# A change to a kernel

A Trainium2 kernel in raw Bass. Each change is traced through the code before it is run; then its result is given, and at the end why.

## The kernel

This version passes the check below. Parts that the changes do not touch are left out, as marked.

~~~python
from contextlib import ExitStack
import concourse.bass as bass
from concourse import mybir
F32 = mybir.dt.float32
I32 = mybir.dt.int32
BF16 = mybir.dt.bfloat16
# ... lines 7 to 12 stand in the diff
D = 128
R = 64
NT = -(-N_NODES // P)
NP = NT * P
HALF = NP // 2
TE = 416
NB = NT + 1
G = 8
NS = -(-(TE + NB) // G) * G
REC = 132
NG = TE // G
# ... lines 24 to 33 stand in the diff
        def sb(name, shape, dt=F32):
            return ctx.enter_context(nc.sbuf_tensor(name, shape, dt))
        def sem(name):
            return ctx.enter_context(nc.semaphore(name))
        def dram(name, shape, dt=F32):
# ... lines 39 to 46 stand in the diff
        SIDE = sb("SIDE", [P, NB, D])
        BIG = sb("BIG", [P, U * NP])
        block = [BIG[:, u * NP:(u + 1) * NP] for u in range(U)]
        whole_side = SIDE[:, :, :].rearrange("p j f -> p (j f)")
        whole_res = RES[:, :, :].rearrange("p j f -> p (j f)")
        whole_x2 = X2[:, :, :].rearrange("p j f -> p (j f)")
        iota_i = whole_side[:, 0:NP].bitcast(I32)
        def area(base, at, n, copies, dt=F32):
            v = base[:, at:at + n * copies]
            v = v.bitcast(dt) if dt != F32 else v
            return v.rearrange("p (c n) -> p c n", c=copies)
# ... lines 58 to 80 left out
        gate_bias = sb("gate_bias", [1, 2, 4 * D])
# ... lines 82 to 88 stand in the diff
        W1_l, W1_r = sb("W1_l", [P, 2 * D]), sb("W1_r", [P, 2 * D])
# ... lines 90 to 92 left out
        ident = sb("ident", [P, P])
# ... lines 94 to 104 stand in the diff
        hi_f = sb("hi_f", [P, TE])
        cut = sb("cut", [P, TE])
        meta = sb("meta", [P, TE, 4])
# ... lines 108 to 110 left out
        tiles_i = sb("tiles_i", [P, NB], I32)
        tiles_s = sb("tiles_s", [P, NB], I32)
        tiles_f = sb("tiles_f", [P, NB])
# ... lines 114 to 120 stand in the diff
        bucket_i = sb("bucket_i", [P, NS], I32)
        H = G // 2
        attr = area(BIG, 0, G * P, 2)[0:R]
        pre = area(whole_res, 0, H * P, 2)
        mag = area(whole_res, 2 * H * P, H * P, 2)
        ex = area(whole_res, 4 * H * P, H * P, 2)
        lg = area(whole_x2, 0, H * P, 2)
# ... lines 128 to 141 stand in the diff
        x_s = sb("x_s", [P, D])
# ... lines 143 to 153 left out
        rstd = sb("rstd", [P, NT])
# ... lines 155 to 161 stand in the diff
                made[name] = sem(name)
            return made[name]
        def ge(eng, name, value):
            if not isinstance(value, int) or value > 0:
                eng.wait_ge(s(name), value)
        def rounds(eng, n, step):
# ... lines 168 to 173 stand in the diff
                n[0] = n[0] + 1
                ins.then_inc(s(name), 1)
                eng.wait_ge(s(name), n[0])
            return link
# ... lines 178 to 183 stand in the diff
            sp.dma_start(src_i, a["src"]).then_inc(s("src_in"), 16)
            sp.dma_start(dst_i, a["dst"]).then_inc(s("dst_in"), 16)
            sp.dma_start(dist, a["edge_weight"]).then_inc(s("dist_in"), 16)
            sp.dma_start(cut[:, :], a["edge_weight1"]).then_inc(s("weight_in"), 16)
            sp.dma_start(X[:, :, 0:D], a["x"].rearrange("(j p) f -> p j f", p=P)).then_inc(s("x_in"), 16)
            sp.wait_ge(s("zeros_set"), 1)
            for k in range(G):
                sp.dma_start(records.rearrange("(k p m) f -> k p (m f)", k=G, p=P)[k], zero_rows)\
                  .then_inc(s("records_cleared"), 16)
# ... lines 193 to 198 left out
            sp.wait_ge(s("pos_ready"), 1)
            rounds(sp, NG // 2, load_attr)
            for v in range(2):
# ... lines 202 to 225 stand in the diff
                stream(q)
            sp.wait_ge(s("L1b_x"), NT)
            sp.dma_start(x_rows.rearrange("(j p) f -> p j f", p=P), X[:, :, 0:D]).then_inc(s("x_rows_out"), 16)
# ... lines 229 to 240 left out
            sp.wait_ge(s("L3b_x"), NT)
            last = NT - 1
            sp.dma_start(out[0:last * P, :].rearrange("(j p) f -> p j f", p=P), X[:, 0:last, 0:D])\
              .then_inc(s("out_done"), 16)
            sp.dma_start(out[last * P:N_NODES, :], X[0:N_NODES - last * P, last, 0:D])\
              .then_inc(s("out_done"), 16)
            sp.wait_ge(s("out_done"), 32)
# ... lines 248 to 253 stand in the diff
            pool.affine_select(out=ident[:, :], in_=ident[:, :], compare_op=ALU.not_equal, fill=1.0, base=0,
                               pattern=[[-1, P]], channel_multiplier=1).then_inc(s("ident_set"), 1)
            pool.affine_select(out=before[:, :], in_=before[:, :], compare_op=ALU.is_ge, fill=0.0, base=-1,
                               pattern=[[1, P]], channel_multiplier=-1).then_inc(s("before_set"), 1)
            pool.wait_ge(s("records_cleared"), 16 * G)
# ... lines 259 to 294 left out
        def _(act):
            weights = [
# ... lines 297 to 302 left out
                (aw1[:, :], a["aw1"]), (ab1[:, :], a["ab1"]), (aw2[:, :], a["aw2"]), (ab2[:, :], a["ab2"]),
# ... lines 304 to 309 stand in the diff
            act.wait_ge(s("dist_clamped"), 1)
            act.activation(dist, picked, ACT.Sin, scale=-PI / CUTOFF, bias=half_pi[:, :]).then_inc(s("cosine"), 1)
            act.wait_ge(s("weights_in"), 16 * len(weights))
            nc.scalar.preload_act_table_set(EXP_AND_LN)
            def filter_functions(o):
                for m in range(4):
# ... lines 316 to 321 left out
                    act.wait_ge(s("ex_ready"), c + 1)
# ... lines 323 to 354 stand in the diff
                act.activation(row_s[0:1, :], bank[3][0:1, 2 * D:3 * D], ACT.Copy).then_inc(s("L0_turned_out"), 1)
                act.wait_ge(s("L0_h"), i + 1)
                act.activation(h_s[:, 0:D], bank[4][:, 0:D], ACT.Identity, bias=b_lin[:, :]).then_inc(s("L0_h_out"), 1)
                act.activation(h_s[:, D:2 * D], bank[4][:, D:2 * D], ACT.Copy).then_inc(s("L0_h_out"), 1)
            each_tile(l0)
            norm("L0")
            def l1(layer):
                def step(i):
                    act.wait_ge(s(f"{layer}_turned"), i + 1)
                    act.activation(t_s[:, :], bank[3][:, 0:3 * D], ACT.Copy).then_inc(s(f"{layer}_turned_out"), 1)
                    act.activation(row_s[:, :], bank[3][0:2, 3 * D:4 * D], ACT.Copy)\
                       .then_inc(s(f"{layer}_turned_out"), 1)
                    act.wait_ge(s(f"{layer}_agg"), i + 1)
                    act.activation(h_s[:, 0:D], bank[4][:, 0:D], ACT.Copy).then_inc(s(f"{layer}_agg_out"), 1)
                    act.wait_ge(s(f"{layer}_gates_in"), i + 1)
                    ge(act, layer + ("_res" if layer == "L1b" else "_x"), i)
                    act.activation(gates[:, :], bank[5][:, 0:2 * D], ACT.Sigmoid).then_inc(s(f"{layer}_gates"), 1)
                    act.wait_ge(s(f"{layer}_new_in"), i + 1)
                    act.activation(g_t[:, 2, :], g_t[:, 1, :], ACT.Tanh).then_inc(s(f"{layer}_new"), 1)
                return step
            each_tile(l1("L1a"))
            each_tile(l1("L1b"))
# ... lines 377 to 400 left out
        def _(dve):
            link = steps(dve, "dve_setup")
            dve.memset(zero_rows, 0.0).then_inc(s("zeros_set"), 1)
            for to, value in ((ones[:, :], 1.0), (ones_t[:, :], 1.0), (eps_t[:, :], EPS), (half_pi[:, :], PI / 2),
                              (half[:, :], 0.5), (X[:, :, D:D + 1], 1.0), (meta[:, :, 3:4], 0.0), (pos[:, :], 0.0)):
                dve.memset(to, value).then_inc(s("consts_set"), 1)
            dve.wait_ge(s("consts_set"), 8)
# ... lines 408 to 415 stand in the diff
                link(dve.tensor_scalar(hot, hi_f[:, :], iota_bucket[:, bass.ds(b, 1)], None, ALU.is_equal))
                link(dve.tensor_tensor_scan(scan, ones_t[:, :], hot, 0.0, ALU.mult, ALU.add))
# ... lines 418 to 436 left out
            link(dve.tensor_copy(tiles_f[:, :], tiles_s[:, :]))
# ... lines 438 to 447 stand in the diff
                    pos[:, :], onehot_all[:, bass.ds(b, 1), :].rearrange("p o t -> p (o t)"),
                    shift[:, bass.ds(b, 1)], pos[:, :], ALU.mult, ALU.add))
            dve.tensor_copy(pos_i[:, :], pos[:, :]).then_inc(s("pos_ready"), 1)
# ... lines 451 to 456 stand in the diff
                dve.tensor_tensor(rec[:, v, w * H:(w + 1) * H, 0:D],
                                  bank[2 + w].rearrange("p (k f) -> p k f", k=H),
                                  cut[:, bass.ds(c * H, H)].unsqueeze(2).to_broadcast([P, H, D]),
                                  ALU.mult).then_inc(s("rec_filter"), 1)
            def filter_vectors(o):
                for m in range(4):
                    c, w, v = 4 * o + m, m % 2, m // 2
                    dve.wait_ge(s("pre_ready"), c + 1)
# ... lines 465 to 474 stand in the diff
                    dve.scalar_tensor_tensor(soft[:, w, :], pre[:, w, :], 0.0, lg[:, w, :], ALU.max, ALU.add)\
# ... lines 476 to 535 stand in the diff
                        i = U * o + u
                        dve.tensor_scalar(tile_of(X, i), tile_of(RES, i), mean[:, bass.ds(i, 1)],
# ... lines 538 to 567 left out
            each_tile("L0", l0)
            def l1(layer, x, final):
                def step(i, sums):
                    link = steps(dve, f"{layer}_steps", (6 if final else 5) * i)
                    link(dve.tensor_copy(x_s[:, :], tile_of(x, i)))
                    link(dve.tensor_scalar(dx[:, :], tile_of(x, i), deg_w[:, bass.ds(i, 1), 1], None, ALU.mult))
                    link(dve.tensor_copy(dcol[:, 0:2], deg_w[:, bass.ds(i, 1), :].rearrange("p o c -> p (o c)")))
                    dve.tensor_copy(y_s[:, :], sums[:, 0:D]).then_inc(s(f"{layer}_taken"), 1)
                    dve.wait_ge(s(f"{layer}_gates"), i + 1)
                    dve.tensor_tensor(g_t[:, 0, :], gates[:, 0:D], bank[5][:, 3 * D:4 * D], ALU.mult)\
                       .then_inc(s(f"{layer}_gated"), 1)
                    dve.wait_ge(s(f"{layer}_gated"), i + 1)
                    dve.tensor_tensor(g_t[:, 1, :], g_t[:, 0, :], bank[5][:, 2 * D:3 * D], ALU.add)\
                       .then_inc(s(f"{layer}_new_in"), 1)
                    dve.wait_ge(s(f"{layer}_new"), i + 1)
                    link(dve.tensor_tensor(g_t[:, 3, :], tile_of(x, i), g_t[:, 2, :], ALU.subtract))
                    link(dve.tensor_tensor(g_t[:, 4, :], gates[:, D:2 * D], g_t[:, 3, :], ALU.mult))
                    if final:
                        link(dve.tensor_tensor(g_t[:, 3, :], g_t[:, 2, :], g_t[:, 4, :], ALU.add))
                        dve.tensor_tensor(tile_of(RES, i), tile_of(X, i), g_t[:, 3, :], ALU.add)\
                           .then_inc(s(f"{layer}_res"), 1)
                    else:
                        dve.tensor_tensor(tile_of(X2, i), g_t[:, 2, :], g_t[:, 4, :], ALU.add)\
                           .then_inc(s(f"{layer}_x"), 1)
# ... lines 592 to 594 left out
            each_tile("L1b", l1("L1b", X2, True))
# ... lines 596 to 650 left out
            def l3b(i, sums):
# ... lines 652 to 654 left out
                dve.tensor_tensor(tile_of(RES, i), y_s[:, :], tile_of(X, i), ALU.add).then_inc(s("L3b_res"), 1)
            each_tile("L3b", l3b)
        @blk.tensor
        def _(pe):
            pe.wait_ge(s("consts_set"), 8)
            pe.wait_ge(s("before_set"), 1)
            pe.wait_ge(s("ident_set"), 1)
            pe.wait_ge(s("counts_ready"), 1)
# ... lines 663 to 675 stand in the diff
                last.then_inc(s("filter_done"), 1)
            def filters(o):
                for m in range(4):
# ... lines 679 to 681 left out
                    ge(pe, "pre_ready", c - 1)
                    pe.matmul(bank[w], fw1[:, :], attr[:, v, w * H * P:(w + 1) * H * P], start=True, stop=True)\
# ... lines 684 to 719 stand in the diff
                def five(o):
                    for u in range(U):
                        i = U * o + u
                        pe.wait_ge(s(f"block_in{u}"), 16 * (q * NO + o + 1))
                        ge(pe, f"{layer}_taken", i - 1)
                        for k in range(len(stages) + 1):
                            for j in range(cuts[k], cuts[k + 1]):
                                last = pe.matmul(bank[u % 3][:, 0:width], block[u][:, j * P:(j + 1) * P],
                                                 x[:, j, 0:width], start=(j == 0), stop=(j == NT - 1),
                                                 skip_group_check=True)
# ... lines 730 to 757 left out
            def l1(layer, t, x):
                def turn(i):
                    pe.wait_ge(s(f"{layer}_taken"), i + 1)
                    pe.transpose(bank[3][:, 0:D], y_s[:, :], ident[:, :])
                    pe.transpose(bank[3][:, D:2 * D], dx[:, :], ident[:, :])
                    pe.transpose(bank[3][:, 2 * D:3 * D], x_s[:, :], ident[:, :])
                    pe.transpose(bank[3][0:2, 3 * D:4 * D], dcol[:, 0:2], ident[:, :]).then_inc(s(f"{layer}_turned"), 1)
# ... lines 765 to 770 left out
                def gate(i):
# ... lines 772 to 774 left out
                    pe.matmul(b5[:, 0:3 * D], h_s[:, 0:D], W_ih[:, t, :], start=True, stop=False,
                              skip_group_check=True)
                    pe.matmul(b5[:, 0:2 * D], xt, W_hh[:, t, 0:2 * D], start=False, stop=False, skip_group_check=True)
                    pe.matmul(b5[:, 3 * D:4 * D], xt, W_hh[:, t, 2 * D:3 * D], start=False, stop=False,
                              skip_group_check=True)
# ... lines 780 to 798 left out
            def l2(o):
# ... lines 800 to 810 left out
                for u in range(U):
                    to = flat[:, 4 * 512 + u * D:4 * 512 + (u + 1) * D]
                    pe.matmul(to, asp[:, u * D:(u + 1) * D], aw2[:, :], start=True, stop=False)
                    last = pe.matmul(to, ones[0:1, :], ab2[:, :], start=False, stop=True)
# ... lines 815 to 820 left out
            def l3_hidden(i):
                pe.wait_ge(s("L3a_turned_out"), i + 1)
                for c in range(2):
                    pe.matmul(bank[4][:, c * D:(c + 1) * D], W1_l[:, c * D:(c + 1) * D], t_s[:, 0:D],
                              start=True, stop=False)
                    last = pe.matmul(bank[4][:, c * D:(c + 1) * D], W1_r[:, c * D:(c + 1) * D], t_s[:, D:2 * D],
# ... lines 827 to 839 left out
def kernel(x, src, dst, edge_attr_64, edge_weight, edge_weight1, L0_gnn_W_lin, L0_gnn_b_lin, L0_gnn_W_msg,
# ... lines 841 to 856 left out
    laid = {
# ... lines 858 to 863 left out
        "wc_b": np.stack([msg_w[:, :, 2 * D], np.asarray(L1_gnn_msg_b)]),
# ... lines 865 to 871 stand in the diff
        "b2": np.concatenate([np.zeros_like(ab2), np.asarray(L3_gnn_b2).reshape(1, D)], axis=1),
# ... lines 873 to 883 left out
~~~

## The check

Each version is built for the chip and then run in the instruction-level simulator with its race detector on. The run must end, and the outputs must be finite and agree with the reference within bounds. A version can fail by a data race, a semaphore race, a deadlock, NaN or inf, wrong values, a read of memory that it has not written, or a refusal by the build. The simulator fills memory that was never written with NaN and refuses most reads of bytes that still belong to an earlier tile.

## Change 1, to the kernel above

~~~diff
--- before.py
+++ after.py
@@ -7,6 +7,7 @@
 F16 = mybir.dt.float16
 ALU = mybir.AluOpType
 ACT = mybir.ActivationFunctionType
+AX = mybir.AxisListType
 P = 128
 N_NODES = 3125
 N_EDGES = 53125
@@ -24,10 +25,19 @@
 SG = NS // G
 U = 5
 NO = NT // U
+CT = 4
+CW = CT * P
+NC = -(-NT // CT)
+KT = 4
+TT = NS // KT
+NPAIR = NC * NS
+RING = 4
+N_WEIGHTS = 26
 EPS = 1e-5
 PI = 3.141592653589793
 CUTOFF = 5.0
 EXP_AND_LN = "natural_log_exp_and_others"
+assert TT <= P and NS <= CW and CW <= 512 and HALF <= 2048
 assert P * TE >= N_EDGES and NO * U == NT and NG % 2 == 0 and SG % 2 == 0
 def build(nc, a, out):
     with ExitStack() as ctx:
@@ -39,8 +49,8 @@
             return nc.dram_tensor(name, shape, dt, kind="Internal").ap()
         records = dram("records", (NS * P, REC))
         x_rows = dram("x_rows", (NP, D))
-        by_source = dram("by_source", (NT, P, NP))
-        by_dest = dram("by_dest", (NT, P, NP))
+        by_source = dram("by_source", (NT, P, NC * CW))
+        by_dest = dram("by_dest", (NC * CT, P, NP))
         X = sb("X", [P, NT, REC])
         X2 = sb("X2", [P, NT, REC])
         RES = sb("RES", [P, NT, D])
@@ -82,7 +92,9 @@
         fw1 = sb("fw1", [R, D])
         fb1 = sb("fb1", [P, 1])
         fw2 = sb("fw2", [P, D])
-        fb2 = sb("fb2", [1, G // 2 * D])
+        fb2 = sb("fb2", [3, G // 2 * D])
+        fb2_parts = sb("fb2_parts", [3, G // 2 * D], BF16)
+        ones16 = sb("ones16", [3, P], BF16)
         aw1, aw2 = sb("aw1", [P, D]), sb("aw2", [P, D])
         ab1 = sb("ab1", [P, 1])
         ab2 = sb("ab2", [1, D])
@@ -94,11 +106,12 @@
         before = sb("before", [P, P])
         ones = sb("ones", [P, P])
         ones_t = sb("ones_t", [P, TE])
-        iota_node = sb("iota_node", [P, NP], F16)
+        iota_local = sb("iota_local", [P, CW], F16)
+        tile_at_i = sb("tile_at_i", [P, KT], I32)
+        tile_at = sb("tile_at", [P, KT])
         iota_one = sb("iota_one", [P, P])
         iota_one16 = sb("iota_one16", [P, P], BF16)
         iota_bucket = sb("iota_bucket", [P, 32])
-        iota_slot = BIG[:, 4 * NP + 2 * NS:4 * NP + 3 * NS]
         eps_t = sb("eps_t", [P, 1])
         half_pi = sb("half_pi", [P, 1])
         half = sb("half", [P, 1])
@@ -114,7 +127,6 @@
         tiles_n = sb("tiles_n", [P, NB])
         ends = sb("ends", [P, NB])
         starts = sb("starts", [P, NB])
-        starts_i = sb("starts_i", [P, NB], I32)
         shift0 = sb("shift0", [P, NB])
         shift = sb("shift", [P, NB])
         bucket_of = sb("bucket_of", [P, NS])
@@ -128,14 +140,46 @@
         soft = area(whole_x2, 2 * H * P, H * P, 2)
         rec = sb("rec", [P, 2, G, REC])
         idx = sb("idx", [P, 2, G], I32)
+        w_part = sb("w_part", [P, TE, 4], BF16)
+        w_rest = area(BIG, 2 * G * P, TE, 2)
+        row_in = area(BIG, 4 * G * P, H * P // 2, 2, BF16).rearrange("p c (k n) -> p c k n", k=H)
+        bucket_in = area(BIG, 5 * G * P, H * NB // 2, 2, BF16).rearrange("p c (k b) -> p c k b", k=H)
+        w_in = area(BIG, 6 * G * P, H * 3 * NB // 2, 2, BF16).rearrange("p c (k w b) -> p c k w b", k=H, w=3)
+        fb2_rest = area(BIG, 7 * G * P, H * D, 2)[0:3]
+        fb2_three = area(BIG, 8 * G * P, H * D // 2, 4, BF16)[0:3]
         smeta = sb("smeta", [P, NS, 4])
         col_f = sb("col_f", [P, NS])
         col_i = sb("col_i", [P, NS], I32)
-        w_part = sb("w_part", [P, NS, 4], BF16)
-        w_rest = area(BIG, 4 * NP, NS, 2)
-        row_hot = sb("row_hot", [P, 2, P], BF16)
-        node_hot = area(BIG, 2 * NP, NP // 2, 2, BF16)
-        wsum3 = sb("wsum3", [P, NT, 4])
+        wsum3 = sb("wsum3", [P, NT])
+        row_c, col_c = BIG[:, 6144:6144 + NS], BIG[:, 6144 + NS:6144 + 2 * NS]
+        iota_slot = BIG[:, 6144 + 2 * NS:6144 + 3 * NS]
+        at = 6144 + 3 * NS
+        row_t = area(BIG, at, KT * P // 2, 1, F16)[0:TT, 0, :]
+        col_t = area(BIG, at + KT * P // 2, KT * P // 2, 1, F16)[0:TT, 0, :]
+        col_next, col_valid, beyond = [BIG[0:TT, at + k * KT * P:at + (k + 1) * KT * P] for k in (1, 2, 3)]
+        pair_hot = area(BIG, at + 4 * KT * P, KT * NS // 2, 2, F16)[0:TT].rearrange("p c (k n) -> p c k n", k=KT)
+        many = sb("many", [TT, NC + 1, KT])
+        member = sb("member", [TT, KT, NC + 1])
+        start_hot = sb("start_hot", [TT, KT, NB])
+        first = sb("first", [TT, KT])
+        counted = sb("counted", [TT, KT])
+        below_end = sb("below_end", [TT, KT, NT])
+        members = sb("members", [TT, NC])
+        chunk_ends = sb("chunk_ends", [TT, NC])
+        chunk_starts = sb("chunk_starts", [TT, NC])
+        chunk_starts_i = sb("chunk_starts_i", [TT, NC], I32)
+        rank_a = sb("rank_a", [TT, KT, NC])
+        pair_rank = sb("pair_rank", [TT, KT, NC])
+        bounds_f = sb("bounds_f", [1, NC, NT])
+        bounds = sb("bounds", [1, 1 + NC * NT], I32)
+        pair_row = whole_side[:, 0:NPAIR]
+        pair_col = whole_x2[:, 0:NPAIR]
+        assert NPAIR <= NB * D and NPAIR <= NT * REC and at + 4 * KT * P + KT * NS <= U * NP
+        stripe = area(BIG, 0, CW, U)
+        turned = area(BIG, U * CW, CW, U)
+        node_hot = area(BIG, 2 * U * CW, CW // 2, RING, BF16)
+        row_hot = sb("row_hot", [P, RING, P], BF16)
+        assert 2 * U * CW + RING * CW // 2 <= 6144
         deg_w = sb("deg_w", [P, NT, 2])
         rdeg = sb("rdeg", [P, NT])
         y_s = sb("y_s", [P, D])
@@ -155,7 +199,6 @@
         PS = ctx.enter_context(nc.psum_tensor("PS", [P, 8, 512], F32))
         bank = [PS[:, k, :] for k in range(8)]
         flat = PS[:, :, :].rearrange("p k n -> p (k n)")
-        W_AT = NP
         made = {}
         def s(name):
             if name not in made:
@@ -168,6 +211,13 @@
             step(0)
             with eng.Fori(1, n) as o:
                 step(o)
+        def chunked(eng, step):
+            step(0, 0)
+            with eng.Fori(1, NO) as o:
+                step(0, o)
+            with eng.Fori(1, NC) as c:
+                with eng.Fori(0, NO) as o:
+                    step(c, o)
         def steps(eng, name, base=0):
             n = [base]
             def link(ins):
@@ -178,6 +228,7 @@
         def load(words, engine, low, high):
             return nc.values_load_multi_w_load_instructions(words, (engine,), min_val=low, max_val=high)[1]
         blk = ctx.enter_context(nc.Block())
+        NORMED = ("L0", "L1b", "L2", "L3b")
         DENSE = ("L0", "L1a", "L1b", "L3a", "L3b")
         @blk.sync
         def _(sp):
@@ -202,24 +253,27 @@
                 sp.wait_ge(s(f"scattered{v}"), 16 * TE // 2)
             sp.dma_start(smeta[:, :, :], records.rearrange("(t p) f -> p t f", p=P)[:, :, D:REC])\
               .then_inc(s("smeta_in"), 16)
-            with sp.Fori(0, NO) as o:
+            def store(c, o):
                 for u in range(U):
                     i = U * o + u
-                    sp.wait_ge(s("stripe_out"), 2 * i + 2)
-                    sp.dma_start(by_dest[:, :, bass.ds(i * P, P)].rearrange("j p n -> p j n"),
-                                 block[0].rearrange("p (j n) -> p j n", n=P)).then_inc(s("stripe_stored"), 16)
-                    sp.wait_ge(s("turned_out"), 2 * i + 2)
-                    sp.dma_start(by_source[bass.ds(i, 1)].rearrange("o p n -> p (o n)"),
-                                 block[1]).then_inc(s("turned_stored"), 16)
-            sp.wait_ge(s("stripe_stored"), 16 * NT)
-            sp.wait_ge(s("turned_stored"), 16 * NT)
+                    k = NT * c + i
+                    sp.wait_ge(s("stripe_out"), k + 1)
+                    sp.dma_start(by_dest[bass.ds(c * CT, CT), :, bass.ds(i * P, P)].rearrange("j p n -> p j n"),
+                                 stripe[:, u, :].rearrange("p (j n) -> p j n", n=P)).then_inc(s(f"stripe_stored{u}"), 16)
+                    sp.wait_ge(s("turned_out"), k + 1)
+                    sp.dma_start(by_source[bass.ds(i, 1), :, bass.ds(c * CW, CW)].rearrange("o p n -> p (o n)"),
+                                 turned[:, u, :]).then_inc(s(f"turned_stored{u}"), 16)
+            chunked(sp, store)
+            for u in range(U):
+                sp.wait_ge(s(f"stripe_stored{u}"), 16 * NC * NO)
+                sp.wait_ge(s(f"turned_stored{u}"), 16 * NC * NO)
             def stream(q):
                 source = by_dest if DENSE[q].startswith("L3") else by_source
                 def load_blocks(o):
                     for u in range(U):
                         i = U * o + u
                         ge(sp, "tile_sums", q * NT + i + 1 - U)
-                        sp.dma_start(block[u], source[bass.ds(i, 1)].rearrange("o p n -> p (o n)"))\
+                        sp.dma_start(block[u], source[bass.ds(i, 1), :, 0:NP].rearrange("o p n -> p (o n)"))\
                           .then_inc(s(f"block_in{u}"), 16)
                 rounds(sp, NO, load_blocks)
             for q in range(3):
@@ -248,6 +302,7 @@
         @blk.gpsimd
         def _(pool):
             pool.iota(iota_i, [[1, NP]], base=-HALF, channel_multiplier=0).then_inc(s("iota_set"), 1)
+            pool.iota(tile_at_i[:, :], [[TT, KT]], base=0, channel_multiplier=1).then_inc(s("iota_set"), 1)
             pool.memset(ident[:, :], 0.0).then_inc(s("pool_filled"), 1)
             pool.memset(before[:, :], 1.0).then_inc(s("pool_filled"), 1)
             pool.wait_ge(s("pool_filled"), 2)
@@ -304,6 +359,7 @@
                 (W1_l[:, :], a["W1_l"]), (W1_r[:, :], a["W1_r"]), (b1[:, :], a["b1"]),
                 (W2[:, :, :], a["W2"]), (b2[:, :], a["b2"]),
             ]
+            assert len(weights) == N_WEIGHTS
             for to, of in weights:
                 act.dma_start(to, of).then_inc(s("weights_in"), 16)
             act.wait_ge(s("consts_set"), 8)
@@ -323,32 +379,37 @@
                     act.activation(lg[:, w, :], ex[:, w, :], ACT.Ln, scale=0.5, bias=half[:, :])\
                        .then_inc(s("lg_ready"), 1)
             rounds(act, NG // 2, filter_functions)
-            act.wait_ge(s("starts_ready"), 1)
-            def stripes(o):
+            act.wait_ge(s("bounds_ready"), 1)
+            begins = load(chunk_starts_i[0:1, :], mybir.EngineType.Activation, 0, NPAIR - NS)
+            for c in range(NC):
+                act.wait_ge(s("pairs_listed"), c + 1)
+                ge(act, "pair_rows_out", c)
+                act.activation(pair_row[:, bass.ds(begins[c], NS)], bank[4 + 2 * (c % 2)][:, 0:NS], ACT.Copy)\
+                   .then_inc(s("pair_rows_out"), 1)
+            def out_turned(c, o, u):
+                k = NT * c + U * o + u
+                ge(act, f"turned_stored{u}", 16 * (NO * c + o))
+                act.wait_ge(s("turned"), k + 1)
+                act.activation(turned[:, u, :], bank[U + u % 3], ACT.Copy).then_inc(s("turned_out"), 1)
+            def stripes(c, o):
+                ends_at = load(bounds[0:1, bass.ds(NT * c + U * o + 1, U)], mybir.EngineType.Activation, 1, NPAIR)
                 for u in range(U):
-                    i = U * o + u
-                    end = act.value_load(starts_i[0:1, bass.ds(i + 1, 1)], min_val=1, max_val=NS)
-                    ge(act, "stripe_stored", 16 * i)
-                    ge(act, "turned", i)
-                    act.wait_ge(s("hot_used"), end)
-                    act.activation(block[0][:, 0:4 * 512], flat[:, 0:4 * 512], ACT.Copy).then_inc(s("stripe_out"), 1)
-                    act.activation(block[0][:, 4 * 512:NP], flat[:, 4 * 512:NP], ACT.Copy).then_inc(s("stripe_out"), 1)
-                    act.activation(wsum3[:, bass.ds(i, 1), 0:3].rearrange("p o c -> p (o c)"),
-                                   flat[:, W_AT:W_AT + 3], ACT.Copy).then_inc(s("wsum_out"), 1)
-                    ge(act, "turned_stored", 16 * i)
-                    act.wait_ge(s("turned"), i + 1)
-                    act.activation(block[1][:, 0:4 * 512], flat[:, 0:4 * 512], ACT.Copy).then_inc(s("turned_out"), 1)
-                    act.activation(block[1][:, 4 * 512:NP], flat[:, 4 * 512:NP], ACT.Copy).then_inc(s("turned_out"), 1)
-            rounds(act, NO, stripes)
+                    ge(act, f"stripe_stored{u}", 16 * (NO * c + o))
+                    act.wait_ge(s("hot_used"), ends_at[u])
+                    act.activation(stripe[:, u, :], bank[u], ACT.Copy).then_inc(s("stripe_out"), 1)
+                    if u:
+                        out_turned(c, o, u - 1)
+                out_turned(c, o, U - 1)
+            chunked(act, stripes)
             def each_tile(step):
                 def five(o):
                     for u in range(U):
                         step(U * o + u)
                 rounds(act, NO, five)
             def norm(layer):
-                act.wait_ge(s(f"{layer}_var"), 1)
+                act.wait_ge(s("norm_var"), NORMED.index(layer) + 1)
                 act.activation(std[:, :], var[:, 3, :], ACT.Sqrt, scale=0.25, bias=eps_t[:, :])\
-                   .then_inc(s(f"{layer}_std"), 1)
+                   .then_inc(s("norm_std"), 1)
             def l0(i):
                 act.wait_ge(s("L0_turned"), i + 1)
                 act.activation(t_s[:, 0:2 * D], bank[3][:, 0:2 * D], ACT.Copy).then_inc(s("L0_turned_out"), 1)
@@ -408,8 +469,12 @@
             dve.wait_ge(s("src_in"), 16)
             link(dve.tensor_scalar(hi_i, src_i, 7, None, ALU.arith_shift_right))
             link(dve.tensor_copy(hi_f[:, :], hi_i))
-            dve.wait_ge(s("iota_set"), 1)
+            dve.wait_ge(s("iota_set"), 2)
             link(dve.tensor_copy(iota_bucket[:, :], iota_i[:, HALF:HALF + 32]))
+            link(dve.tensor_copy(iota_local[:, :], iota_i[:, HALF:HALF + CW]))
+            link(dve.tensor_copy(iota_one[:, :], iota_i[:, HALF + 1:HALF + 1 + P]))
+            link(dve.tensor_copy(iota_one16[:, :], iota_i[:, HALF + 1:HALF + 1 + P]))
+            link(dve.tensor_copy(tile_at[:, :], tile_at_i[:, :]))
             def rank(b):
                 link = steps(dve, "rank_steps", 5 * b)
                 hot = onehot_all[:, bass.ds(b, 1), :].rearrange("p o t -> p (o t)")
@@ -438,10 +503,9 @@
             link(dve.tensor_scalar(tiles_n[:, :], tiles_f[:, :], 1.0, None, ALU.max))
             link(dve.tensor_tensor_scan(ends[:, :], ones_t[:, 0:NB], tiles_n[:, :], 0.0, ALU.mult, ALU.add))
             link(dve.tensor_tensor(starts[:, :], ends[:, :], tiles_n[:, :], ALU.subtract))
-            link(dve.tensor_copy(starts_i[:, :], starts[:, :]))
             link(dve.tensor_scalar(shift0[:, :], starts[:, :], float(P), -1.0, ALU.mult, ALU.add))
-            link(dve.tensor_tensor(shift[:, :], bank[0][:, 0:NB], shift0[:, :], ALU.add))
-            dve.tensor_copy(starts_i[:, :], starts[:, :]).then_inc(s("starts_ready"), 1)
+            dve.tensor_tensor(shift[:, :], bank[0][:, 0:NB], shift0[:, :], ALU.add).then_inc(s("starts_ready"), 1)
+            dve.wait_ge(s("starts_ready"), 1)
             with dve.Fori(0, NB) as b:
                 link_b = steps(dve, "pos_steps", b)
                 link_b(dve.scalar_tensor_tensor(
@@ -451,6 +515,24 @@
             dve.wait_ge(s("cosine"), 1)
             link(dve.tensor_scalar(scan, dist, 1.0, 0.5, ALU.add, ALU.mult))
             link(dve.tensor_tensor(cut[:, :], scan, inside, ALU.mult))
+            dve.wait_ge(s("records_cleared"), 16 * G)
+            link(dve.tensor_copy(w_part[:, :, 0], meta[:, :, 2]))
+            link(dve.tensor_tensor(w_rest[:, 0, :], meta[:, :, 2], w_part[:, :, 0], ALU.subtract))
+            link(dve.tensor_copy(w_part[:, :, 1], w_rest[:, 0, :]))
+            link(dve.tensor_tensor(w_rest[:, 1, :], w_rest[:, 0, :], w_part[:, :, 1], ALU.subtract))
+            link(dve.tensor_copy(w_part[:, :, 2], w_rest[:, 1, :]))
+            dve.wait_ge(s("weights_in"), 16 * N_WEIGHTS)
+            dve.wait_ge(s("ident_set"), 1)
+            link(dve.memset(ones16[:, :], 1.0))
+            link(dve.tensor_copy(fb2_three[:, 0, :], fb2[:, :]))
+            link(dve.tensor_tensor(fb2_rest[:, 0, :], fb2[:, :], fb2_three[:, 0, :], ALU.subtract))
+            link(dve.tensor_copy(fb2_three[:, 1, :], fb2_rest[:, 0, :]))
+            link(dve.tensor_tensor(fb2_rest[:, 1, :], fb2_rest[:, 0, :], fb2_three[:, 1, :], ALU.subtract))
+            link(dve.tensor_scalar(fb2_three[:, 2, :], fb2_three[:, 0, :], ident[0:3, 0:1], None, ALU.mult))
+            link(dve.scalar_tensor_tensor(fb2_three[:, 3, :], fb2_three[:, 1, :], ident[0:3, 1:2], fb2_three[:, 2, :],
+                                          ALU.mult, ALU.add))
+            dve.scalar_tensor_tensor(fb2_parts[:, :], fb2_rest[:, 1, :], ident[0:3, 2:3], fb2_three[:, 3, :],
+                                     ALU.mult, ALU.add).then_inc(s("bias_parts"), 1)
             def scale_filter(c, m):
                 w, v = m % 2, m // 2
                 dve.wait_ge(s("filter_done"), c + 1)
@@ -465,10 +547,22 @@
                     ge(dve, "ex_ready", c - 1)
                     dve.scalar_tensor_tensor(mag[:, w, :], pre[:, w, :], -1.0, pre[:, w, :], ALU.mult, ALU.min)\
                        .then_inc(s("mag_ready"), 1)
+                    ge(dve, "weights_summed", c - 1)
+                    dve.tensor_tensor(row_in[:, w, :, :], iota_one16[:, :].unsqueeze(1).to_broadcast([P, H, P]),
+                                      meta[:, bass.ds(c * H, H), 0:1].to_broadcast([P, H, P]), ALU.is_equal)\
+                       .then_inc(s("weights_placed"), 1)
+                    dve.tensor_tensor(bucket_in[:, w, :, :], iota_bucket[:, 0:NB].unsqueeze(1).to_broadcast([P, H, NB]),
+                                      hi_f[:, bass.ds(c * H, H)].unsqueeze(2).to_broadcast([P, H, NB]), ALU.is_equal)\
+                       .then_inc(s("buckets_in"), 1)
                     if m or not isinstance(o, int):
                         scale_filter(c - 1, (m - 1) % 4)
+                    dve.wait_ge(s("buckets_in"), c + 1)
+                    dve.tensor_tensor(w_in[:, w, :, :, :], bucket_in[:, w, :, :].unsqueeze(2).to_broadcast([P, H, 3, NB]),
+                                      w_part[:, bass.ds(c * H, H), 0:3].unsqueeze(3).to_broadcast([P, H, 3, NB]),
+                                      ALU.mult).then_inc(s("weights_placed"), 1)
                     if w == 0:
                         ge(dve, f"scattered{v}", o * (16 * G))
+                        dve.sem_inc(s("dve_turns"), 1)
                         dve.tensor_copy(rec[:, v, :, D:REC], meta[:, bass.ds(c * H, G), :]).then_inc(s("rec_data"), 1)
                     dve.wait_ge(s("lg_ready"), c + 1)
                     ge(dve, "filter_done", c - 1)
@@ -476,60 +570,104 @@
                        .then_inc(s("soft_ready"), 1)
             rounds(dve, NG // 2, filter_vectors)
             scale_filter(2 * NG - 1, 3)
-            link(dve.tensor_copy(iota_node[:, :], iota_i))
-            link(dve.tensor_copy(iota_one[:, :], iota_i[:, HALF + 1:HALF + 1 + P]))
-            link(dve.tensor_copy(iota_one16[:, :], iota_i[:, HALF + 1:HALF + 1 + P]))
+            dve.wait_ge(s("weights_summed"), 2 * NG)
+            link(dve.tensor_copy(deg_w[:, :, 0], bank[4][:, 0:NT]))
+            link(dve.tensor_tensor(wsum3[:, :], deg_w[:, :, 0], bank[4][:, NB:NB + NT], ALU.add))
+            link(dve.tensor_tensor(deg_w[:, :, 0], wsum3[:, :], bank[4][:, 2 * NB:2 * NB + NT], ALU.add))
             link(dve.tensor_copy(iota_slot, iota_i[:, HALF:HALF + NS]))
             link(dve.memset(bucket_of[:, :], 0.0))
             for b in range(NB - 1):
                 link(dve.scalar_tensor_tensor(bucket_of[:, :], iota_slot, ends[:, b:b + 1], bucket_of[:, :],
                                               ALU.is_ge, ALU.add))
             link(dve.tensor_copy(bucket_i[:, :], bucket_of[:, :]))
-            dve.wait_ge(s("weights_in"), 16 * 26)
             for t in range(2):
                 link(dve.tensor_tensor(gate_bias[:, t, 0:2 * D], b_ih[:, t, 0:2 * D], b_hh[:, t, 0:2 * D], ALU.add))
                 link(dve.tensor_copy(gate_bias[:, t, 2 * D:3 * D], b_ih[:, t, 2 * D:3 * D]))
                 link(dve.tensor_copy(gate_bias[:, t, 3 * D:4 * D], b_hh[:, t, 2 * D:3 * D]))
+            for k in range(KT):
+                link(dve.tensor_scalar(start_hot[:, k, :], starts[0:TT, :], tile_at[0:TT, k:k + 1], None, ALU.is_equal))
+                link(dve.tensor_scalar(below_end[:, k, :], ends[0:TT, 0:NT], tile_at[0:TT, k:k + 1], None, ALU.is_gt))
+            link(dve.tensor_reduce(first[:, :], start_hot[:, :, :], AX.X, ALU.max))
+            link(dve.tensor_scalar(counted[:, :], tile_at[0:TT, :], starts[0:TT, NT:NT + 1], None, ALU.is_lt))
+            link(dve.memset(many[:, :, :], 0.0))
             dve.wait_ge(s("smeta_in"), 16)
-            link(dve.tensor_scalar(col_f[:, :], smeta[:, :, 1], -float(HALF), None, ALU.add))
-            link(dve.tensor_copy(w_part[:, :, 0], smeta[:, :, 2]))
-            link(dve.tensor_tensor(w_rest[:, 0, :], smeta[:, :, 2], w_part[:, :, 0], ALU.subtract))
-            link(dve.tensor_copy(w_part[:, :, 1], w_rest[:, 0, :]))
-            link(dve.tensor_tensor(w_rest[:, 1, :], w_rest[:, 0, :], w_part[:, :, 1], ALU.subtract))
-            link(dve.tensor_copy(w_part[:, :, 2], w_rest[:, 1, :]))
+            link(dve.tensor_copy(row_c, smeta[:, :, 0]))
+            dve.tensor_copy(col_c, smeta[:, :, 1]).then_inc(s("slots_split"), 1)
             dve.tensor_copy(col_i[:, :], smeta[:, :, 1]).then_inc(s("slot_tables"), 1)
-            def one_hots(t, r):
-                ge(dve, "hot_used", t - 1)
-                dve.tensor_scalar(node_hot[:, r, :] if isinstance(t, int) else
+            dve.wait_ge(s("slots_turned"), 1)
+            link(dve.tensor_copy(row_t, bank[0][0:TT, :]))
+            link(dve.tensor_scalar(col_t, bank[1][0:TT, :], -float(HALF), None, ALU.add))
+            link(dve.tensor_scalar(col_next, bank[1][0:TT, :], 1.0, None, ALU.add))
+            link(dve.scalar_tensor_tensor(col_valid, row_t, 0.0, col_next, ALU.is_gt, ALU.mult))
+            for c in range(NC):
+                link(dve.tensor_scalar(beyond, col_valid, float(c * CW), None, ALU.is_gt))
+                link(dve.tensor_reduce(many[:, c, :], beyond.rearrange("p (k n) -> p k n", k=KT), AX.X, ALU.add))
+            link(dve.tensor_tensor(member[:, :, 0:NC].rearrange("p k c -> p c k"), many[:, 0:NC, :],
+                                   many[:, 1:NC + 1, :], ALU.is_gt))
+            link(dve.tensor_tensor(member[:, :, 0:NC], member[:, :, 0:NC],
+                                   first[:, :].unsqueeze(2).to_broadcast([TT, KT, NC]), ALU.max))
+            link(dve.tensor_tensor(member[:, :, 0:NC], member[:, :, 0:NC],
+                                   counted[:, :].unsqueeze(2).to_broadcast([TT, KT, NC]), ALU.mult))
+            dve.memset(bounds[:, 0:1], 0).then_inc(s("members_ready"), 1)
+            dve.wait_ge(s("pairs_ranked"), 1)
+            link(dve.tensor_copy(members[:, :], bank[2][0:TT, 32:32 + NC]))
+            link(dve.tensor_tensor_scan(chunk_ends[:, :], ones_t[0:TT, 0:NC], members[:, :], 0.0, ALU.mult, ALU.add))
+            link(dve.tensor_tensor(chunk_starts[:, :], chunk_ends[:, :], members[:, :], ALU.subtract))
+            link(dve.tensor_copy(chunk_starts_i[:, :], chunk_starts[:, :]))
+            link(dve.tensor_tensor(bounds_f[:, :, :], bank[3][0:1, 0:NC * NT].rearrange("p (c i) -> p c i", c=NC),
+                                   chunk_starts[0:1, :].unsqueeze(2).to_broadcast([1, NC, NT]), ALU.add))
+            link(dve.tensor_copy(bounds[:, 1:1 + NC * NT], bounds_f[:, :, :].rearrange("p c i -> p (c i)")))
+            link(dve.scalar_tensor_tensor(rank_a[:, :, :], bank[2][0:TT, 0:32].rearrange("p (k c) -> p k c", k=KT)[:, :, 0:NC],
+                                          1.0, member[:, :, 0:NC], ALU.add, ALU.mult))
+            dve.tensor_scalar(pair_rank[:, :, :], rank_a[:, :, :], -1.0, None, ALU.add).then_inc(s("bounds_ready"), 1)
+            dve.wait_ge(s("bounds_ready"), 1)
+            begins = load(chunk_starts_i[0:1, :], mybir.EngineType.DVE, 0, NPAIR - NS)
+            def pair_cols(c):
+                dve.wait_ge(s("pairs_listed"), c + 1)
+                ge(dve, "pair_cols_out", c)
+                dve.tensor_scalar(pair_col[:, bass.ds(begins[c], NS)], bank[5 + 2 * (c % 2)][:, 0:NS],
+                                  float(HALF - c * CW), None, ALU.add).then_inc(s("pair_cols_out"), 1)
+            for c in range(NC):
+                ge(dve, "pairs_listed", c - 1)
+                for k in range(KT):
+                    dve.tensor_scalar(pair_hot[:, c % 2, k, :], iota_local[0:TT, 0:NS], pair_rank[:, k, c:c + 1], None,
+                                      ALU.is_equal).then_inc(s("pairs_hot"), 1)
+                if c:
+                    pair_cols(c - 1)
+            pair_cols(NC - 1)
+            dve.wait_ge(s("pair_cols_out"), NC)
+            dve.wait_ge(s("pair_rows_out"), NC)
+            def one_hots(q, r):
+                ge(dve, "hot_used", q - (RING - 1))
+                dve.tensor_scalar(node_hot[:, r, :] if isinstance(q, int) else
                                   node_hot[:, bass.ds(r, 1), :].rearrange("p o n -> p (o n)"),
-                                  iota_node[:, :], col_f[:, bass.ds(t, 1)], None, ALU.is_equal)\
+                                  iota_local[:, :], pair_col[:, bass.ds(q, 1)], None, ALU.is_equal)\
                    .then_inc(s("hot_ready"), 1)
-                dve.tensor_scalar(row_hot[:, r, :] if isinstance(t, int) else
+                dve.tensor_scalar(row_hot[:, r, :] if isinstance(q, int) else
                                   row_hot[:, bass.ds(r, 1), :].rearrange("p o n -> p (o n)"),
-                                  iota_one16[:, :], smeta[:, bass.ds(t, 1), 0], None, ALU.is_equal)\
+                                  iota_one16[:, :], pair_row[:, bass.ds(q, 1)], None, ALU.is_equal)\
                    .then_inc(s("hot_ready"), 1)
-            one_hots(0, 0)
-            one_hots(1, 1)
-            used_tiles = dve.value_load(starts_i[0:1, NT:NT + 1], min_val=NT, max_val=NS)
-            with dve.Fori(2, used_tiles) as t:
-                one_hots(t, t % 2)
-            dve.wait_ge(s("wsum_out"), NT)
-            link(dve.tensor_tensor(wsum3[:, :, 3], wsum3[:, :, 0], wsum3[:, :, 1], ALU.add))
-            link(dve.tensor_tensor(deg_w[:, :, 0], wsum3[:, :, 3], wsum3[:, :, 2], ALU.add))
+            for q in range(RING):
+                one_hots(q, q)
+            all_pairs = load(bounds[0:1, NC * NT:NC * NT + 1], mybir.EngineType.DVE, NC * NT, NPAIR)[0]
+            with dve.Fori(RING, all_pairs) as q:
+                one_hots(q, q % RING)
+            dve.wait_ge(s("stripe_out"), NC * NT)
             def tile_of(T, i):
                 return T[:, bass.ds(i, 1), 0:D].rearrange("p o f -> p (o f)")
             def statistics(i):
                 return dve.bn_stats(stats[:, bass.ds(i, 1), :].rearrange("p o f -> p (o f)"), tile_of(RES, i))
             def norm(layer):
-                link = steps(dve, f"{layer}_norm")
+                n = NORMED.index(layer)
+                link = steps(dve, "norm_steps", 6 * n)
                 link(dve.tensor_tensor(var[:, 0, :], stats[:, :, 1], stats[:, :, 4], ALU.subtract))
                 link(dve.tensor_tensor(var[:, 1, :], var[:, 0, :], var[:, 0, :], ALU.mult))
                 link(dve.tensor_tensor(var[:, 2, :], stats[:, :, 2], stats[:, :, 5], ALU.add))
                 dve.scalar_tensor_tensor(var[:, 3, :], var[:, 2, :], 4.0 / D, var[:, 1, :], ALU.mult, ALU.add)\
-                   .then_inc(s(f"{layer}_var"), 1)
+                   .then_inc(s("norm_var"), 1)
                 link(dve.tensor_tensor(var[:, 0, :], stats[:, :, 1], stats[:, :, 4], ALU.add))
                 link(dve.tensor_scalar(mean[:, :], var[:, 0, :], 0.5, None, ALU.mult))
-                dve.wait_ge(s(f"{layer}_std"), 1)
+                dve.wait_ge(s("norm_std"), n + 1)
                 link(dve.reciprocal(rstd[:, :], std[:, :]))
                 with dve.Fori(0, NO) as o:
                     for u in range(U):
@@ -663,13 +801,14 @@
             pe.matmul(bank[0][:, 0:NB], before[:, :], counts[:, :], start=True, stop=True)
             pe.matmul(bank[0][:, 32:32 + NB], ones[:, :], counts[:, :], start=True, stop=True)\
               .then_inc(s("ranks_before"), 1)
-            pe.wait_ge(s("weights_in"), 16 * 26)
+            pe.wait_ge(s("weights_in"), 16 * N_WEIGHTS)
+            pe.wait_ge(s("bias_parts"), 1)
             pe.wait_ge(s("starts_ready"), 1)
             def second(c, m):
                 w = m % 2
                 pe.wait_ge(s("soft_ready"), c + 1)
                 ge(pe, "rec_filter", c - 1)
-                pe.matmul(bank[2 + w], ones[0:1, :], fb2[:, :], start=True, stop=False)
+                pe.matmul(bank[2 + w], ones16[:, :], fb2_parts[:, :], start=True, stop=False)
                 for k in range(H):
                     last = pe.matmul(bank[2 + w][:, k * D:(k + 1) * D], soft[:, w, k * P:(k + 1) * P], fw2[:, :],
                                      start=False, stop=(k == H - 1))
@@ -684,36 +823,73 @@
                       .then_inc(s("hidden_done"), 1)
                     if m or not isinstance(o, int):
                         second(c - 1, (m - 1) % 4)
+                    pe.wait_ge(s("weights_placed"), 2 * c + 2)
+                    for k in range(H):
+                        last = pe.matmul(bank[4][:, 0:3 * NB], row_in[:, w, k, :],
+                                         w_in[:, w, k, :, :].rearrange("p w b -> p (w b)"),
+                                         start=(isinstance(c, int) and c == 0 and k == 0), stop=True,
+                                         skip_group_check=True)
+                    last.then_inc(s("weights_summed"), 1)
             rounds(pe, NG // 2, filters)
             second(2 * NG - 1, 3)
             pe.wait_ge(s("rec_filter"), 2 * NG)
-            stripe_cuts = [(k * 512, min(512, NP - k * 512)) for k in range(-(-NP // 512))]
-            def count(t, first):
-                r = t % 2
-                pe.wait_ge(s("hot_ready"), 2 * t + 2)
-                for at, n in stripe_cuts:
-                    pe.matmul(flat[:, at:at + n], row_hot[:, bass.ds(r, 1), :].rearrange("p o n -> p (o n)"),
-                              node_hot[:, bass.ds(r, 1), at:at + n].rearrange("p o n -> p (o n)"),
-                              start=first, stop=True, skip_group_check=True)
-                pe.matmul(flat[:, W_AT:W_AT + 3], row_hot[:, bass.ds(r, 1), :].rearrange("p o n -> p (o n)"),
-                          w_part[:, bass.ds(t, 1), 0:3].rearrange("p o c -> p (o c)"),
-                          start=False, stop=True, skip_group_check=True).then_inc(s("hot_used"), 1)
-            def buckets(o):
+            pe.wait_ge(s("slots_split"), 1)
+            for k in range(KT):
+                pe.transpose(bank[0][0:TT, k * P:(k + 1) * P], row_c[:, k * TT:(k + 1) * TT], ident[:, :])
+                last = pe.transpose(bank[1][0:TT, k * P:(k + 1) * P], col_c[:, k * TT:(k + 1) * TT], ident[:, :])
+            last.then_inc(s("slots_turned"), 1)
+            pe.wait_ge(s("members_ready"), 1)
+            for k in range(KT):
+                for before_k in range(k):
+                    pe.matmul(bank[2][0:TT, 8 * k:8 * k + NC], ones[0:TT, 0:TT], member[:, before_k, 0:NC],
+                              start=(before_k == 0), stop=False)
+                pe.matmul(bank[2][0:TT, 8 * k:8 * k + NC], before[0:TT, 0:TT], member[:, k, 0:NC],
+                          start=(k == 0), stop=True)
+            for k in range(KT):
+                pe.matmul(bank[2][0:TT, 32:32 + NC], ones[0:TT, 0:TT], member[:, k, 0:NC],
+                          start=(k == 0), stop=(k == KT - 1))
+            for c in range(NC):
+                for k in range(KT):
+                    last = pe.matmul(bank[3][0:1, c * NT:(c + 1) * NT], member[:, k, c:c + 1], below_end[:, k, :],
+                                     start=(k == 0), stop=(k == KT - 1))
+            last.then_inc(s("pairs_ranked"), 1)
+            for c in range(NC):
+                pe.wait_ge(s("pairs_hot"), KT * (c + 1))
+                ge(pe, "pair_rows_out", c - 1)
+                ge(pe, "pair_cols_out", c - 1)
+                for of, to in ((row_t, bank[4 + 2 * (c % 2)]), (col_t, bank[5 + 2 * (c % 2)])):
+                    for k in range(KT):
+                        last = pe.matmul(to[:, 0:NS], of[:, k * P:(k + 1) * P], pair_hot[:, c % 2, k, :],
+                                         start=(k == 0), stop=(k == KT - 1))
+                last.then_inc(s("pairs_listed"), 1)
+            pe.wait_ge(s("pair_rows_out"), NC)
+            pe.wait_ge(s("pair_cols_out"), NC)
+            def count(q, u, starting):
+                r = q % RING
+                pe.wait_ge(s("hot_ready"), 2 * q + 2)
+                pe.matmul(bank[u], row_hot[:, bass.ds(r, 1), :].rearrange("p o n -> p (o n)"),
+                          node_hot[:, bass.ds(r, 1), :].rearrange("p o n -> p (o n)"),
+                          start=starting, stop=True, skip_group_check=True).then_inc(s("hot_used"), 1)
+            def turn(c, o, u):
+                k = NT * c + U * o + u
+                pe.wait_ge(s("stripe_out"), k + 1)
+                ge(pe, "turned_out", k - 1)
+                for j in range(CT):
+                    last = pe.transpose(bank[U + u % 3][:, j * P:(j + 1) * P], stripe[:, u, j * P:(j + 1) * P],
+                                        ident[:, :])
+                last.then_inc(s("turned"), 1)
+            def buckets(c, o):
+                cuts = load(bounds[0:1, bass.ds(NT * c + U * o, U + 1)], mybir.EngineType.PE, 0, NPAIR)
                 for u in range(U):
-                    i = U * o + u
-                    start = pe.value_load(starts_i[0:1, bass.ds(i, 1)], min_val=0, max_val=NS - 1)
-                    end = pe.value_load(starts_i[0:1, bass.ds(i + 1, 1)], min_val=1, max_val=NS)
-                    ge(pe, "turned_out", 2 * i)
-                    count(start, True)
-                    with pe.Fori(start + 1, end) as t:
-                        count(t, False)
-                    pe.wait_ge(s("stripe_out"), 2 * i + 2)
-                    pe.wait_ge(s("wsum_out"), i + 1)
-                    for j in range(NT):
-                        last = pe.transpose(flat[:, j * P:(j + 1) * P], block[0][:, j * P:(j + 1) * P], ident[:, :])
-                    last.then_inc(s("turned"), 1)
-            rounds(pe, NO, buckets)
-            pe.wait_ge(s("turned_out"), 2 * NT)
+                    ge(pe, "stripe_out", NT * c + U * (o - 1) + u + 1)
+                    count(cuts[u], u, True)
+                    with pe.Fori(cuts[u] + 1, cuts[u + 1]) as q:
+                        count(q, u, False)
+                    if u:
+                        turn(c, o, u - 1)
+                turn(c, o, U - 1)
+            chunked(pe, buckets)
+            pe.wait_ge(s("turned_out"), NC * NT)
             def dense(q, x, width, stages):
                 layer = DENSE[q]
                 cuts = [NT * k // (len(stages) + 1) for k in range(len(stages) + 2)]
@@ -865,7 +1041,7 @@
         "W_ih": np.asarray(L1_gnn_gru_Wih).transpose(2, 0, 1), "W_hh": np.asarray(L1_gnn_gru_Whh).transpose(2, 0, 1),
         "b_ih": np.asarray(L1_gnn_gru_bih)[None], "b_hh": np.asarray(L1_gnn_gru_bhh)[None],
         "fw1": L2_gnn_fw1, "fb1": col(L2_gnn_fb1), "fw2": L2_gnn_fw2,
-        "fb2": np.tile(np.asarray(L2_gnn_fb2), G // 2)[None],
+        "fb2": np.tile(np.asarray(L2_gnn_fb2), (3, G // 2)),
         "aw1": L2_gnn_aw1, "ab1": col(L2_gnn_ab1), "aw2": L2_gnn_aw2, "ab2": ab2,
         "W1_l": L3_gnn_W1_l, "W1_r": L3_gnn_W1_r, "b1": col(L3_gnn_b1, 2),
         "W2": np.concatenate([halves(L3_gnn_W2_l), halves(L3_gnn_W2_r)], axis=2),
~~~

### Trace

1. Hunks in order.
 - Constants: CT=4, CW=512, NC=ceil(25/4)=7, KT=4, TT=NS/4, NPAIR=7·NS, RING=4. N_NODES=3125 gives NT=25, NP=3200, HALF=1600, NB=26, NS=ceil(442/8)·8=448, TT=112, NPAIR=3136.
 - DRAM: by_source (25,128,3584), by_dest (28,128,3200).
 - SBUF: fb2 becomes 3 rows; fb2_parts, ones16, iota_local, tile_at and pair tables are new; starts_i, iota_node, the old node_hot are removed; many views alias BIG, SIDE, X2.
 - sync: per-u stripe and turned stores. gpsimd: a second iota on iota_set.
 - act: pair_row copies, stripes, shared norm_var/norm_std.
 - dve: weight parts, bias parts, bucket_in/w_in, pair ranking, one_hots over pairs.
 - pe: weight sums in bank 4, slot transposes, ranks, pair lists, count and turn.
 - host: fb2 tiled to (3, 4·D).

2. Layout of BIG (5·3200=16000 words). In the filter phase: attr 0–2047 (2·G·P, 64 partitions); w_rest at 2048, 2·416=832, to 2880; row_in at 4096, 2·(4·128/2=256)=512, to 4608; bucket_in at 5120, 2·52=104; w_in at 6144, 2·156=312, to 6456; fb2_rest at 7168, 1024, to 8192; fb2_three at 8192, 4·256=1024, to 9216. None of these overlap each other. The pair phase: row_c 6144–6592, col_c to 7040, iota_slot to 7488, at=7488; row_t 7488–7744; col_t 7744–8000; col_next at 8000, col_valid 8512, beyond 9024–9536; pair_hot at 9536, 2·(4·448/2=896)=1792, to 11328. The assertion `at + 4*KT*P + KT*NS` = 7488+2048+1792=11328 holds. Stripe 0–2560, turned 2560–5120, node_hot 5120 plus 4·256=1024, to 6144. The assertion holds with equality.

3. Do early tenants of BIG collide? Edge inputs and onehot_all sit in left-out lines, and scan/dist/picked also live there or elsewhere. `dve.wait_ge(s("records_cleared"), 16 * G)` precedes w_rest, which orders it after zero_rows is read. The attr loads wait on pos_ready, incremented before the cosine part. Whether zero_rows or dist occupies 4096 onward is hidden, but w_rest and fb2_rest follow the last use of scan/inside in `cut` on DVE with link. Nothing printed contradicts it. ACT's write of dist is awaited by `cosine`. The old kernel's wait on records_cleared by DVE being new suggests zero_rows lies there, and this wait closes it.

4. w_part [P,TE,4] BF16 is written in columns 0..2 and read 0:3. meta column 2 (weight) is in left-out lines; the old path copied meta into rec and read smeta column 2, so the same column is valid per edge. row_in compares iota_one16 (bf16 1..128, exact) with meta column 0, `row+1`, since the old row_hot compared smeta column 0 with iota_one16. Padding edges: smeta column 0 zero for empty slots. For padded edge positions (53248−53125=123) the old kernel scattered meta too; their source bucket is presumably 25 (NB−1, dropped), since weight read takes 0:NT. That is the role of NB=NT+1. hi_f is src>>7, unless overwritten; hi_f is written once in printed lines and `rank` reads it.

5. Weight sum in bank 4: out columns 0:78 = 3·26. bank[4][:,0:NT], NB:NB+NT, 2NB:2NB+NT are the three parts. start only at c==0,k==0, where o is int 0 in `rounds` step(0); m=0 gives c=0. Later matmuls accumulate: bits were cleared over the bank by the first then set by it over all 78 columns. Are other matmuls in bank 4 during filters? hidden uses bank[w], second uses bank[2+w]; none. Counts `weights_placed`: two per c (row_in, w_in), so `2*c+2`. Could the wait be met by a different increment? Both come in order from DVE: row_in(c+1) comes after w_in(c), on the same queue. 2c+2 needs 2c+2 increments, so both of c. Fine. Reuse: `ge(dve, "weights_summed", c - 1)` before row_in slot w of c: c−2's sum is done at value c−1. bucket_in(w) at c is read by w_in at c−2 on the same engine; w_in(c−2) completion: weights_summed ≥ c−1 implies PE saw weights_placed 2(c−2)+2. Closed.

6. Deadlock in filters? DVE at c: mag, row_in, bucket_in, then scale_filter(c−1) waits filter_done c, then w_in. PE at c: hidden(c), second(c−1) → soft_ready(c), which DVE produced at the end of c−1; then weights_placed 2c+2. DVE's scale_filter(c−1) needs second(c−1), which PE emits before waiting on weights_placed; no cycle. hidden(c) waits pre_ready c−1. DVE's pre_ready(c) precedes all of it. `dve.sem_inc(s("dve_turns"), 1)` has no waiter in the printed lines.

7. The bias: `fb2_three[:,2]` = hi·ident[:,0], [3]=mid·ident[:,1]+[2], parts=rest·ident[:,2]+[3]. Row 0 carries hi, row 1 mid, row 2 the last part. ones16 [3,128] by fb2_parts [3,512] gives hi+mid+lo. The second matmul in bank 2+w is fp32 while the first is bf16; each matmul's operands match. All start at partition 0. bias_parts is awaited by PE before. fb2 load: weights_in 16·26 with the assertion. ident_set is awaited. memset to ones16 is bf16. DVE needs weights_in and no ACT dependency loops: ACT's cosine comes before its weights wait.

8. PE waits bias_parts, then starts_ready; DVE starts_ready needs bank[0] ranks issued before. No cycle. `shift` overlap with DVE reading bank 0 while PE hidden writes: PE waits starts_ready, fired by the shift instruction. The old order had this too.

9. deg_w sum: reading bank 4 after weights_summed 2·NG=104; two tensor_tensor with one PSUM input each. Then PE writes banks 4–7 in pair lists, only after pairs_hot from DVE, later in DVE order, with link waits. iota_slot 7040–7488 overlays fb2_rest, long consumed. row_c/col_c overlay w_in 6144–6456: PE finished (weights_summed).

10. iota_i lies in SIDE (first 3200 words); pair_row is SIDE 0:3136. iota_slot copied earlier by DVE with link; ACT writes pair_row after bounds_ready. SIDE as zero_rows or onehot_all elsewhere: DVE is past. X2 as pair_col: lg and soft live there; PE's soft read ended before rec_filter 104, DVE waited through filter_done. lg by ACT consumed. pair_col size 3136 ≤ 3300. Does X2 need a ones column 128 later? Only X's is set; L1a writes X2 0:D.

11. Slots: row_c[:, k·112:(k+1)·112] transposes into bank[0][0:112, k·128...]. fp32, legal. bank 0/1 were last read by DVE/ACT pre evacuation; rec_filter 104 implies all. Then tile t = k·112+partition; tile_at = iota pattern [[112,4]], channel multiplier 1: consistent. row_t in F16: 0..128 exact. col_t = col−1600, −1600..1600, exact in f16 below 2048. Empty slots have column 0 if zeros; row 0.

12. col_valid = (row>0)·(col+1). `many[c]` counts col+1 > 512c, i.e. col ≥ 512c. member = many[c]>many[c+1], with column NC zero from the memset. Bucket's first tile is member of every chunk; counted = tile < starts[NT], excluding the junk bucket. `first` also flags start_hot for bucket 25 but counted zeroes it. tiles_n max 1 gives distinct starts. tensor_reduce outputs fp32. The write of member through a rearranged view [p c k] is a strided 3-D pattern; legal. many[:,c,:] for c up to NC−1.

13. Ranks: PE bank[2][0:112, 8k:8k+7] is the prefix count over earlier tiles: ones over earlier k plus `before` (strict: j<p). Groups in one bank run sequentially, each finishing before the next start, so clearing bits is harmless. Zero region clears bits only. Columns 32..39 hold totals. below_end [tile, i] = ends[i] > tile; bank[3] sum = members of c in tiles before end of bucket i: cumulative count. bounds[1+c·25+i] = chunk_start + cumulative. 7·25=175 ≤ 512. starts of `first` over TT rows: starts[0:TT] equal on all partitions given ones-matmul counts.

14. pair_rank=(rank+1)·member−1: −1 for non-members. pair_hot[tile, n] = n==rank. Matmul row_t[112, 128]ᵀ × pair_hot[112, 448] gives [slot-lane, pair]: rows. Sizes: members per chunk ≤ NS. The row_t partition is the tile, column is p: `rearrange("(t p) f -> p t f")` transposed; correct. pair lists write at begins[c] width 448: overwritten tails are junk past the count, then next chunk covers them. WAW order: each engine writes pair_row in order, on one engine; ACT writes c then c+1 overlap in queue. Ordered for each by program order only; the next line waits `ge(act, "pair_rows_out", c)`, closing it; likewise pair_cols_out.

15. pair_col value: col−1600+1600−512c = col−512c, in one_hots against iota_local 0..511 f16. Outside values do not match; zeros in empty slots have row 0, no match in 1..128. Scalars fp32 from SIDE/X2 beside f16 streams are legal. The tail after the last chunk is unread: all_pairs is the end bound.

16. pairs_hot: DVE waits `pairs_listed` c−1 before refilling slot c%2; PE waits 4(c+1). PE bank reuse waits pair_rows_out c−1. Bank 4 at c=0: ACT reads bank 4/6, DVE 5/7. PE at c=1 writes 6,7. No shared bank.

17. Main loop. Count(q): hot_ready 2q+2; one_hots waits hot_used q−3: slot q−4 is released at value q−3. Stripe waits: PE `ge(stripe_out, 25c+5(o−1)+u+1)` frees bank u. At c=0,o=0 the value ≤0 is skipped; at c=1, o=0 register gives 21+u, right. In Fori(0,NO) values are expressions; with c=1 positive. ACT: `stripe_stored{u}` 16(5c+o), before overwrite of stripe u, and PE's transposing of stripe u: is it finished? ACT in round o+1 writes stripe u after out_turned(o,U−1), which waited turned for all of round o. Closed. turned banks 5+u%3: u=0..4 → 5,6,7,5,6; next round u=0 → 5. `turned_out` k−1 awaited before turn k: bank of k−3 or k−2 (u=4 is 6, next u=1 is 6 at distance 2; u=3 is 5, next u=0 distance 2) needs turned_out ≥ k−1. Exactly covered.

18. Deadlock: PE count u, turn u−1 needs stripe_out u−1; ACT waits hot_used end(u) before stripe u, then out_turned(u−1). PE count(u) precedes turn(u−1). No cycle. Turn 4 needs turned_out of 2 done by ACT before stripe 4 is complete? turned_out(k−1=3rd) arrives at ACT after stripe u=3. Fine. Is hot_used end exact? Bounds are monotonic, each ≥1 pair since first tile is a member. cuts[u] index NT·c+U·o+u is consistent. Loaded U+1 words: bounds[0..175].

19. Loads: ACT reads chunk_starts_i/bounds after bounds_ready; DVE after it; PE reads bounds without a bounds wait but after pairs_listed chain from pairs_hot, issued after DVE's bounds_ready wait. Closed. NP=3200 read of by_source 0:NP in 3584. by_dest rows 25..27 zeros, written, unread; by_dest [c·4, 4] max 28. block loads overwrite BIG after stores: sync waits both. But node_hot, 5120–6144, and pair tables in BIG are finished? Stripe stores imply all counts done.

20. Shared norm semaphores: norm_steps base 6n; links in norm before the loop: tt, tt, tt, ts-add, ts-mean, reciprocal = 3+2+1 = 6. NORMED count 4 matches. norm_var, norm_std one each. X and RES: RES held pre/mag/ex; L0 uses later. DVE `stripe_out` NC·NT wait precedes SIDE and X2 reuse; the last one_hots read is DVE's own.

21. SBUF growth: removed iota_node 6400 B, old row_hot/w_part/starts_i roughly 4 KiB; added iota_local 1024, w_part 3328, fb2_parts 1024, row_hot 1024, small tables about 416+448·... many 128, member 128, start_hot 416, below_end 400, bounds 704+700, ranks 224 and so on. Net is a shrink.

22. No fault was reached. The riskiest new access is the stripe/turned ring on BIG and PSUM banks, closed by `ge(pe, "turned_out", k - 1)` and `ge(act, f"stripe_stored{u}", ...)`. Residual doubt lies in left-out layout lines and multi-word loads. Forecast: it passes.

Verdict before the run: it passes the check (chance of passing: 77 in 100).

### Result

The version passed the check.

## Why change 1 passed

A near version failed with a data race:

~~~text
RaceCondition: Single-core race (core 0)
WRITE(BIG) without proper synchronization with prior op READ(BIG) that updates records_cleared to 128, but this WRITE only waited on records_cleared >= 0. The prior op is SDMA packets on HWDGE queue of SP (qSPDynamicHW) engines 0,1,2,3,4,5,6,7,8,9,10,11,12,13,14,15 (#12 on engine 0).
Prior Instruction I-65 :  SP DMACopy out=[dt.float32@records_set+6623232:[[7392, 128], [1, 7392]]] in=[dt.float32@BIG_set+5408:[[16000, 128], [1, 7392]]] queue=qSPDynamicHW mode=Copy oob_is_err=True cce_op=AluOpType.bypass single_packet=False ant_dge_precooked=True  update:S[records_cleared]+=16
[cut]
~~~

From that version to this one:

~~~diff
--- before.py
+++ after.py
@@ -516,4 +516,5 @@
             link(dve.tensor_scalar(scan, dist, 1.0, 0.5, ALU.add, ALU.mult))
             link(dve.tensor_tensor(cut[:, :], scan, inside, ALU.mult))
+            dve.wait_ge(s("records_cleared"), 16 * G)
             link(dve.tensor_copy(w_part[:, :, 0], meta[:, :, 2]))
             link(dve.tensor_tensor(w_rest[:, 0, :], meta[:, :, 2], w_part[:, :, 0], ALU.subtract))
@@ -562,4 +563,5 @@
                     if w == 0:
                         ge(dve, f"scattered{v}", o * (16 * G))
+                        dve.sem_inc(s("dve_turns"), 1)
                         dve.tensor_copy(rec[:, v, :, D:REC], meta[:, bass.ds(c * H, G), :]).then_inc(s("rec_data"), 1)
                     dve.wait_ge(s("lg_ready"), c + 1)
@@ -820,4 +822,6 @@
                     pe.matmul(bank[w], fw1[:, :], attr[:, v, w * H * P:(w + 1) * H * P], start=True, stop=True)\
                       .then_inc(s("hidden_done"), 1)
+                    if m or not isinstance(o, int):
+                        second(c - 1, (m - 1) % 4)
                     pe.wait_ge(s("weights_placed"), 2 * c + 2)
                     for k in range(H):
@@ -827,6 +831,4 @@
                                          skip_group_check=True)
                     last.then_inc(s("weights_summed"), 1)
-                    if m or not isinstance(o, int):
-                        second(c - 1, (m - 1) % 4)
             rounds(pe, NG // 2, filters)
             second(2 * NG - 1, 3)
~~~

The likeliest place to break was the reuse of `zero_rows` before its DMAs had finished reading it. The message gives its extent: `BIG` columns 5408 to 12800 (7392 words), read by the SP DMAs that count `records_cleared` up to 128.

The change makes DVE write there early. `fb2_three` covers 8192 to 9216, `fb2_rest` 7168 to 8192 and `w_in` 6144 to 6456. `w_rest` (2048 to 2880), `row_in` (4096 to 4608) and `bucket_in` (5120 to 5224) lie below.

`dve.wait_ge(s("records_cleared"), 16 * G)` stands before all of these and waits for 128, all eight DMAs. The near version lacked it, and the checker reported a write that waited only on `records_cleared >= 0`. The message does not name the writing instruction; likely it is `link(dve.tensor_copy(fb2_three[:, 0, :], fb2[:, :]))`. The waits on `weights_in` and `ident_set` do not help: Pool raises `ident_set` before it waits for the clears.

In the kernel before the change, the printed DVE writes to this range after the `memset` of `zero_rows`, `node_hot` from 6400, followed `smeta_in`, which SP starts after waiting for the scatters. The scatter lines are left out, but presumably come behind Pool's own wait for the clears.

The rule, from the message, is that a write needs proper synchronization with the earlier read's completion; here, a wait on `records_cleared`. The Trainium skill's DMA page says only the full count shows a DMA done.

On a chip. No chip run of this version is shown, and a pass in the simulator leaves that open.

The trace in hindsight. The forecast was right. Two details are wrong. Step 20's "ts-add" is a `tensor_tensor`, so its six links are four `tensor_tensor`, one `tensor_scalar` and the reciprocal, not 3+2+1 as it sorts them; the total of 6 holds. Step 13's totals fill columns 32 to 38 of `bank[2]`, since NC is 7, not 32..39. Step 3 decided it: it noted that the new `records_cleared` wait comes before the new DVE writes and closes the overlap. It rested on a guess, "suggests zero_rows lies there", because the line that places `zero_rows` is left out; the near version's message confirms 5408 to 12800. Step 22 named the stripe and turned ring as the riskiest access instead, and its recounted bound, `turned_out` at least k−1 with a smallest bank distance of 2, holds. Step 4's padding bucket rested on left-out lines. The pass settles in the simulator the doubts about left-out layout and multi-word loads.

To carry over. When a change places new scratch over a buffer that DMAs still read as a source, compare the column ranges and find, on the writing engine, a wait for the full count of those DMAs, or for work that another engine started behind such a wait, before its first write in the overlap.
